# A change to a kernel

A Trainium2 kernel in raw Bass. Each change is traced through the code before it is run; then its result is given, and at the end why.

## The inputs

From the reference program:

~~~python
kernel_name = 'mk_adaln_d1_jaxref_r4_8c4886'
_drawn_inputs = setup_inputs
def setup_inputs(seed: int=0):
    np.random.seed(seed)
    _w = jnp.asarray
    def _L0_attn_setup():
        import jax, jax.numpy as jnp
        import numpy as np
        B, S, D = (4, 512, 256)
        key = jax.random.key(seed)
        k1, k2 = jax.random.split(key)
        x = jax.random.normal(k1, (B, S, D), dtype=jnp.float32)
        W = jax.random.normal(k2, (2 * D, D), dtype=jnp.float32) * 0.02
        return {'x': x, 'W': W}
    _L0_attn_in = _L0_attn_setup()
    def _L0_ffn_setup():
        import jax, jax.numpy as jnp
        import numpy as np
        H = 256
        I = 128
        E = 32
        TOP_K = 6
        N_GROUP = 8
        TOPK_GROUP = 4
        SCALE = 2.5
        N_SHARED = 2
        SI = I * N_SHARED
        B, S = (2, 256)
        key = jax.random.key(seed)
        ks = jax.random.split(key, 8)
        x = jax.random.normal(ks[0], (B, S, H), jnp.float32)
        gate_weight = jax.random.normal(ks[1], (E, H), jnp.float32) * 0.02
        e_score_correction_bias = jax.random.normal(ks[2], (E,), jnp.float32) * 0.01
        experts_gate_up = jax.random.normal(ks[3], (E, 2 * I, H), jnp.float32) * 0.02
        experts_down = jax.random.normal(ks[4], (E, H, I), jnp.float32) * 0.02
        shared_gate_w = jax.random.normal(ks[5], (SI, H), jnp.float32) * 0.02
        shared_up_w = jax.random.normal(ks[6], (SI, H), jnp.float32) * 0.02
        shared_down_w = jax.random.normal(ks[7], (H, SI), jnp.float32) * 0.02
        return {'x': x, 'gate_weight': gate_weight, 'e_score_correction_bias': e_score_correction_bias, 'experts_gate_up': experts_gate_up, 'experts_down': experts_down, 'shared_gate_w': shared_gate_w, 'shared_up_w': shared_up_w, 'shared_down_w': shared_down_w}
    _L0_ffn_in = _L0_ffn_setup()
    _L0_c = _w((lambda *s: np.random.randn(*s).astype(np.float32) * 0.05)(8, 256))
    _L0_wmod = _w((lambda *s: np.random.randn(*s).astype(np.float32) * 0.05)(256, 6 * 256) * 256 ** (-0.5))
    _d = {'L0_attn_x': _L0_attn_in['x'], 'L0_attn_W': _L0_attn_in['W'], 'L0_ffn_gate_weight': _L0_ffn_in['gate_weight'], 'L0_ffn_e_score_correction_bias': _L0_ffn_in['e_score_correction_bias'], 'L0_ffn_experts_gate_up': _L0_ffn_in['experts_gate_up'], 'L0_ffn_experts_down': _L0_ffn_in['experts_down'], 'L0_ffn_shared_gate_w': _L0_ffn_in['shared_gate_w'], 'L0_ffn_shared_up_w': _L0_ffn_in['shared_up_w'], 'L0_ffn_shared_down_w': _L0_ffn_in['shared_down_w'], 'L0_c': _L0_c, 'L0_wmod': _L0_wmod}
    _x0 = _d['L0_attn_x']
    _d['L0_attn_x'] = jax.random.normal(jax.random.fold_in(jax.random.key(seed), 1), (8, 512, 256), dtype=_x0.dtype)
    del _x0
    return _d
def setup_inputs(seed=0):
    import zlib
    import numpy as np
    out = dict(_drawn_inputs(seed))
    spreads = {}
    factors = {'L0_ffn_gate_weight': 8.0,
     'L0_ffn_e_score_correction_bias': 8.0,
     'L0_ffn_experts_gate_up': 8.0,
     'L0_ffn_experts_down': 8.0,
     'L0_ffn_shared_gate_w': 8.0,
     'L0_ffn_shared_up_w': 8.0,
     'L0_ffn_shared_down_w': 8.0}
    for name, (base, spread) in spreads.items():
        noise = np.random.default_rng([zlib.crc32(name.encode()), seed]).standard_normal(out[name].shape)
        drawn = base * np.exp(spread * noise) if base else spread * noise
        out[name] = jnp.asarray(drawn.astype(out[name].dtype))
    for name, factor in factors.items():
        out[name] = (out[name] * factor).astype(out[name].dtype)
    return out
~~~

## The kernel

This version passes the check below. Parts that the changes do not touch are left out, as marked.

~~~python
from contextlib import ExitStack
import concourse.bass as bass
from concourse import mybir
P = 128
ALU = mybir.AluOpType
ACT = mybir.ActivationFunctionType
AX = mybir.AxisListType
F32 = mybir.dt.float32
BF16 = mybir.dt.bfloat16
I32 = mybir.dt.int32
U32 = mybir.dt.uint32
I16 = mybir.dt.int16
LN_EPS = 1e-5
MIN_GATE = 0.25
MASKED = -1e30
NO_VALUE, CHOSEN = -3e38, -2e38
N_GROUP, TOPK_GROUP, TOP_K, ROUTE_SCALE = 8, 4, 6, 2.5
SA, CA, GA, SB, CB, GB = range(6)
RSQRT_SEED = 0x5F3759DF
NEWTON = 3
XG = 8
YT = 8
PE_ROWS = 4
def build_adaln_block(nc, x, wT, gateT, bias, guT, dnT, sguT, sdnT, cT, wmod, out):
    B, S, D = x.shape
    E = gateT.shape[1]
    I = dnT.shape[1]
    SI = sdnT.shape[0]
    KD = D // P
    KI = SI // P
    NT = S // P
    T = B * S
    NM = 6 * D
    EG = E // N_GROUP
    CAP = T + P
    ROWS = E * CAP + P
    DEST, WEIGHT, ROW = D, D + E // 2, D + E // 2 + E
    BLOCKS = T * TOP_K // P + E
    NH = -(-BLOCKS // P)
    SURE = ((B - 1) * S * TOP_K - E * (P - 1)) // P // XG * XG
    SLOTS = 2 * E + 1
    LAST_TABLE = 5
    assert NH == 2 and P <= SURE
    with ExitStack() as ctx:
        def sb(name, shape, dt=F32):
            return ctx.enter_context(nc.sbuf_tensor(name, shape, dt))
        def sem(name):
            return ctx.enter_context(nc.semaphore(name))
        xs = sb("xs", [P, B * NT, D])
# ... lines 50 to 57 left out
        earlier = sb("earlier", [P, P], BF16)
        ones_bf = sb("ones_bf", [P, P], BF16)
        before = sb("before", [P, N_GROUP, N_GROUP])
# ... lines 61 to 69 left out
        wT_s = early(KD * 2 * D).rearrange("p (k n) -> p k n", k=KD)
        normal_x = early(NT * D).rearrange("p (t d) -> p t d", t=NT)
# ... lines 72 to 84 left out
        st = sb("st", [P, 2 * NT, 6])
# ... lines 86 to 91 left out
        rows = [sb(f"rows{p}", [P, NT, ROW]) for p in (0, 1)]
        hT = sb("hT", [P, KD, S])
        KT = sb("KT", [P, KD, S])
        V = sb("V", [P, NT, D])
        h2T = sb("h2T", [P, KD, S])
# ... lines 97 to 100 left out
        sh = sb("sh", [P, KI, S])
# ... lines 102 to 150 left out
        gate_dram = nc.dram_tensor("gate_dram", [2, B, D], F32)
        sorted_dram = nc.dram_tensor("sorted_dram", [ROWS, ROW], F32)
        y_dram = nc.dram_tensor("y_dram", [T * TOP_K, D], F32)
        bank = [ctx.enter_context(nc.psum_tensor(f"bank{i}", [P, 512], F32)) for i in range(8)]
        gate_bank = bank[7]
        modT_bank = [bank[n][:, 0:2 * KD * B].rearrange("p (j k b) -> p j k b", j=2, k=KD) for n in (3, 5)]
        MODT = {SA: 0, CA: 1, SB: 2, CB: 3}
# ... lines 158 to 167 left out
        gates_ready = sem("gates_ready")
        gates_stored = sem("gates_stored")
        ga_loaded = sem("ga_loaded")
        h_returned = sem("h_returned")
        rows_returned = sem("rows_returned")
# ... lines 173 to 179 left out
        attend_steps = sem("attend_steps")
# ... lines 181 to 185 left out
        modT_ready = sem("modT_ready")
# ... lines 187 to 189 left out
        h_ready = sem("h_ready")
        h_turned = sem("h_turned")
        hT_ready = sem("hT_ready")
        kt_mm = sem("kt_mm")
        KT_ready = sem("KT_ready")
# ... lines 195 to 202 left out
        o_scaled = sem("o_scaled")
        x2_ready = sem("x2_ready")
        h2_ready = sem("h2_ready")
# ... lines 206 to 212 left out
        rank_read = sem("rank_read")
# ... lines 214 to 219 left out
        share_gated = sem("share_gated")
        share_added = sem("share_added")
# ... lines 222 to 247 left out
        def apart(eng):
            eng.sem_inc(waits_apart, 1)
        def run_batches(eng, front, attention):
            front(0, 0, 0)
            attention(0, 0, 0, False, True)
            attention(1, 0, 1, True, True)
            with eng.Fori(1, B // 2 - 1) as m:
                attention(2 * m, m, 0, True, True)
                attention(2 * m + 1, m, 1, True, True)
            attention(B - 2, B // 2 - 1, 0, True, True)
            attention(B - 1, B // 2 - 1, 1, True, False)
        def attended_in(i):
            return bank[7 if i < NT - 1 else 5]
        def turned_in(i):
            return bank[6 if i < NT - 1 else 4]
        def first_slot(b):
            return 0 if isinstance(b, int) and b == 0 else NT
        def chain(eng, steps, base):
            done = [0]
            def link(ins):
                done[0] += 1
                ins.then_inc(steps, 1)
                eng.wait_ge(steps, base + done[0])
            link.done = done
            return link
        def run_blocks(eng, stages, skew, begin_turn=None, later=None):
            deep = max(skew)
            def one(r, q, k):
                for stage, s in zip(stages, skew):
                    if isinstance(r, int) and not 0 <= r - s < BLOCKS:
                        continue
                    stage(r - s, q + (k - s) // XG, (k - s) % XG, k - s)
# ... lines 280 to 294 left out
        def tile_of(buf, b, i):
            return buf[:, bass.ds(NT * b + i, 1), :].rearrange("p a d -> p (a d)")
# ... lines 297 to 385 left out
        def _(pool):
# ... lines 387 to 415 left out
            def scatter(b, p, tiles, columns=range(TOP_K)):
                pool.wait_ge(pos_ready, b + 1)
                apart(pool)
                pool.wait_ge(h2_ready, 2 * (b + 1))
                apart(pool)
                for t in tiles:
                    for j in columns:
                        g.indirect_dma_start(
                            out=sorted_dram[:, :], out_offset=bass.IndirectOffsetOnAxis(
                                ap=pos[p][:, t, j:j + 1].bitcast(U32), axis=0),
                            in_=rows[p][:, t, :], in_offset=None).then_inc(scattered[p], 16)
            def add_share(b):
                pool.wait_ge(share_gated, b + 1)
                apart(pool)
                for c in range(NT // 2):
                    two = xs[:, bass.ds(NT * b + 2 * c, 2), :]
                    last = g.tensor_tensor(two, two, sh[:, c, :].rearrange("p (a d) -> p a d", a=2), ALU.add)
                last.then_inc(share_added, 1)
            def front(b, m, p):
                pass
            def attention(b, m, p, late, more):
                if not (isinstance(b, int) and b < 2):
                    scatter(b - 2, p, LATER)
                if late:
                    add_share(b - 1)
                    scatter(b - 1, 1 - p, SOONER)
            SOONER, LATER = range(NT - 1), range(NT - 1, NT)
            run_batches(pool, front, attention)
            scatter(B - 2, B % 2, LATER)
            add_share(B - 1)
            scatter(B - 1, (B - 1) % 2, range(NT // 2))
            def scatter_outputs(i, q, n, at):
                pool.wait_ge(dest_ready, i + 1)
                apart(pool)
                pool.wait_ge(y_ready, i + 1)
                apart(pool)
                g.indirect_dma_start(
# ... lines 453 to 460 left out
        def _(pe):
            mm = nc.tensor.matmul
            def turn_h(b, p):
                pe.wait_ge(front_normal, NT * b + NT)
                if isinstance(b, int) and b == 0:
                    turned_to = [bank[1], bank[4]]
                else:
                    turned_to = bank
                if not (isinstance(b, int) and b < 2):
                    pe.wait_ge(share_gated, b - 1)
                for k in range(KD):
                    for t in range(NT):
                        last = nc.tensor.transpose(turned_to[k][:, P * t:P * (t + 1)], normal_x[:, t, P * k:P * (k + 1)],
                                                   ident[:])
                    last.then_inc(h_turned, 1)
            pe.wait_ge(silu_c_steps, 3)
            def turned_modulation(n):
                for k in range(KD):
                    for kk in range(KD):
                        last = mm(modT_bank[MODT[n] // 2][:, MODT[n] % 2, k, :], wmod_s[:, kk, D * n + P * k:D * n + P * (k + 1)],
                                  silu_c[:, kk, :], start=(kk == 0), stop=(kk == KD - 1))
                return last
# ... lines 483 to 493 left out
            turned_modulation(SB)
            turned_modulation(CB).then_inc(modT_mm, 1)
            pe.wait_ge(w_loaded, 16 * 3)
            def front(b, m, p):
                if not (isinstance(b, int) and b == 0):
                    turn_h(b, p)
                pe.wait_ge(hT_ready, KD * b + KD)
                if not (isinstance(b, int) and b < 2):
                    pe.wait_ge(rank_read, b - 1)
                for c in range(KD):
                    for k in range(KD):
                        last = mm(bank[2 + c][:], wT_s[:, k, P * c:P * (c + 1)], hT[:, k, :],
                                  start=(k == 0), stop=(k == KD - 1))
                    last.then_inc(kt_mm, 1)
                for t in range(NT):
                    if t % 2 == 0:
                        pe.wait_ge(KT_ready, KD * b + t // 2 + 1)
                    for k in range(KD):
                        last = mm(bank[2 + t // 2][:, D * (t % 2):D * (t % 2 + 1)], hT[:, k, P * t:P * (t + 1)],
                                  wT_s[:, k, D:2 * D], start=(k == 0), stop=(k == KD - 1))
                    if t % 2 == 1:
                        last.then_inc(v_mm, 1)
            def back(source, bank_of, tiles):
                for t in tiles:
                    for k in range(KD):
                        at = D * (t % 2) + P * k
                        last = nc.tensor.transpose(bank_of[:, at:at + P], source[:, k, P * t:P * (t + 1)], ident[:])
                return last
            def back_h(b):
                back(hT, bank[6], range(0, 2)).then_inc(h_returned, 1)
                back(hT, bank[1], range(2, 4)).then_inc(h_returned, 1)
            def share(b, c):
                if c == 0:
                    pe.wait_ge(V_ready, 2 * (b + 1) + 2 if not (isinstance(b, int) and b == B - 1) else 2 * B)
                else:
                    pe.wait_ge(share_hidden, KI * b + c)
                for n in range(2):
                    if c == 0 and n == 1:
                        pe.wait_ge(h2_ready, 2 * b + 1)
                        back(h2T, bank[1], range(2, 4)).then_inc(rows_returned, 1)
                    for k in range(KD):
                        last = mm(bank[2 + n][:], sgu_s[:, k, SI * n + P * c:SI * n + P * (c + 1)], h2T[:, k, :],
                                  start=(k == 0), stop=(k == KD - 1))
                last.then_inc(share_mm, 1)
            def share_out(b):
                pe.wait_ge(share_hidden, KI * b + KI)
                pe.wait_ge(h2_ready, 2 * b + 2)
                for t in range(NT):
                    for c in range(KI):
                        last = mm(bank[t // 2][:, D * (t % 2):D * (t % 2 + 1)], sh[:, c, P * t:P * (t + 1)],
                                  sdn_s[:, c, :], start=(c == 0), stop=(c == KI - 1))
                last.then_inc(share_down, 1)
            def rank_of(b):
                pe.wait_ge(share_hidden, KI * b + KI)
                pe.wait_ge(sel_ready, b + 1)
                flat = sel[:].rearrange("p t e -> p (t e)")
                mm(bank[2][:, 0:NT * E], earlier[:], flat, start=True, stop=False, skip_group_check=True)
                for t in range(1, NT):
                    mm(bank[2][:, E * t:E * NT], ones_bf[:], flat[:, 0:E * (NT - t)], start=False, stop=(t == NT - 1),
                       skip_group_check=True)
                for t in range(NT):
                    last = mm(bank[3][:, 0:E], ones_bf[:], sel[:, t, :], start=(t == 0), stop=(t == NT - 1))
                last.then_inc(rank_mm, 1)
            def score(b, i):
                keys = P * (i + 1)
                for k in range(KD):
                    mm(bank[4 + i % 2][:, 0:keys], hT[:, k, P * i:P * (i + 1)], KT[:, k, 0:keys],
                       start=(k == 0), stop=False)
                mm(bank[4 + i % 2][:, P * i:keys], ident_bf[:], causal[:], start=False, stop=True
                   ).then_inc(scored, 1)
            def attention(b, m, p, late, more):
                def turn(i):
                    pe.wait_ge(probs_ready, NT * b + i + 1)
                    for j in range(i + 1):
                        last = nc.tensor.transpose(turned_in(i)[:, P * j:P * (j + 1)], probs[i % 2][:, P * j:P * (j + 1)],
                                                   ident[:])
                    last.then_inc(probs_turned, 1)
                def attend(i):
                    pe.wait_ge(pT_ready, NT * b + i + 1)
                    if i == 0:
                        pe.wait_ge(V_ready, 2 * b + 2)
                        if late:
                            pe.wait_ge(esig_ready, b)
                    elif i < NT - 1:
                        pe.wait_ge(o_scaled, NT * b + i)
                    for j in range(i + 1):
                        last = mm(attended_in(i)[:, 0:D], pT_s[i % 2][:, P * j:P * (j + 1)], V[:, j, :], start=(j == 0),
                                  stop=(j == i))
                    last.then_inc(attended, 1)
                if not late:
                    score(b, 0)
                    pe.wait_ge(modT_ready, 2)
                    score(b, 1)
                    back_h(b)
                    pe.wait_ge(h_ready, 2)
                if late:
                    if isinstance(b, int) and b == 1 or not isinstance(b, int) or b:
# ... lines 591 to 599 left out
                attend(1)
                if late:
                    rank_of(b - 1)
                    share_out(b - 1)
                turn(2)
                turn(3)
                attend(2)
                attend(3)
                if more:
                    front(b + 1, None, 1 - p)
                    score(b + 1, 0)
                    pe.wait_ge(o_scaled, NT * (b + 1))
                    score(b + 1, 1)
                    back_h(b + 1)
                pe.wait_ge(norm2_normal, NT * b + NT)
                if late and not more:
                    pe.wait_ge(share_gated, b)
                for k in range(KD):
                    if more and k == 1:
                        pe.wait_ge(h_ready, 2 * (b + 2))
                    for t in range(NT):
                        last = nc.tensor.transpose(bank[k][:, P * t:P * (t + 1)], normal_x[:, t, P * k:P * (k + 1)],
                                                   ident[:])
                    last.then_inc(h2_turned, 1)
                pe.wait_ge(h2T_ready, KD * b + KD)
                for t in range(NT):
                    for k in range(KD):
                        last = mm(bank[7][:, E * t:E * (t + 1)], h2T[:, k, P * t:P * (t + 1)], gateT_s[:, k, :],
                                  start=(k == 0), stop=(k == KD - 1))
                last.then_inc(logits_mm, 1)
                back(h2T, bank[1], range(0, 2)).then_inc(rows_returned, 1)
            run_batches(pe, front, attention)
            def turn_table(bank_of, columns):
                for c in columns:
                    for j, values in enumerate((table_e, table_r)):
                        at = P * (j * len(columns) + c - columns[0])
                        last = nc.tensor.transpose(bank_of[0:1, at:at + P], values[:, c:c + 1], ident[:])
                last.then_inc(table_turned, 1)
            pe.wait_ge(rank_read, B - 1)
            share(B - 1, 0)
            pe.wait_ge(table_ready, 1)
            turn_table(bank[6], range(NH))
            share(B - 1, 1)
            share_out(B - 1)
            rank_of(B - 1)
            pe.wait_ge(share_gated, B)
            pe.wait_ge(table_loaded, 1)
            pe.wait_ge(down_loaded, 16)
# ... lines 648 to 689 left out
        def _(act):
# ... lines 691 to 698 left out
            def normal_front(b, p):
# ... lines 700 to 707 left out
                normal(b, first_slot(b), front_normal)
            def normal_rows(b, p, m):
                act.wait_ge(stats_ready, b + 2)
                apart(act)
                normal(b, 0, norm2_normal)
            def return_h(b, p):
                if not (isinstance(b, int) and b < 2):
                    act.wait_ge(o_scaled, NT * (b - 1))
                for c, n in enumerate((6, 1)):
                    act.wait_ge(h_returned, 2 * b + c + 1)
                    copy(h[p][:, 2 * c:2 * c + 2, :].rearrange("p a d -> p (a d)"), bank[n][:]).then_inc(h_ready, 1)
            def return_rows(b, p, m, c):
                if c == 0 and not (isinstance(b, int) and b < 2):
                    act.wait_ge(scattered[p], 16 * NT * TOP_K * m)
                act.wait_ge(rows_returned, 2 * b + c + 1)
                copy(rows[p][:, 2 * c:2 * c + 2, 0:D], bank[1][:].rearrange("p (a d) -> p a d", a=2)
                     ).then_inc(h2_ready, 1)
            def modulate(out, source, b, k, scale, offset):
                one = lambda n: modT[:, MODT[n], k, bass.ds(b, 1)]
                return a(out, source, ACT.Identity, bias=one(offset), scale=one(scale))
            def front(b, m, p):
                if isinstance(b, int) and b == 0:
                    act.wait_ge(modT_ready, 1)
                for k in range(KD):
                    act.wait_ge(h_turned, KD * b + k + 1)
                    apart(act)
                    turned = [bank[1], bank[4]][k] if isinstance(b, int) and b == 0 else bank[k]
                    modulate(hT[:, k, :], turned[:], b, k, CA, SA).then_inc(hT_ready, 1)
                for c in range(KD):
                    act.wait_ge(kt_mm, KD * b + c + 1)
                    copy(KT[:, c, :], bank[2 + c][:]).then_inc(KT_ready, 1)
                for c in range(2):
                    act.wait_ge(v_mm, 2 * b + c + 1)
                    copy(V[:, 2 * c:2 * c + 2, :].rearrange("p a d -> p (a d)"), bank[2 + c][:]).then_inc(V_ready, 1)
                return_h(b, p)
                if not (isinstance(b, int) and b == 0):
                    normal_rows(b - 1, 1 - p, m if p == 1 else m - 1)
            def share(b, c):
                act.wait_ge(share_mm, KI * b + c + 1)
                a(th[:], bank[2][:], ACT.Tanh, scale=0.5).then_inc(tanh_ready, 1)
            def attention(b, m, p, late, more):
                def exps(i):
                    keys = P * (i + 1)
                    act.wait_ge(max_ready, NT * b + i + 1)
                    if i >= 2:
                        act.wait_ge(probs_turned, NT * b + i - 1)
                    a(probs[i % 2][:, 0:keys], bank[4 + i % 2][:, 0:keys], ACT.Exp, bias=negmax[:, i:i + 1],
                      accum_out=rowsum[:, i:i + 1]).then_inc(probs_ready, 1)
                def copy_turned(i):
                    act.wait_ge(probs_turned, NT * b + i + 1)
                    if i >= 2:
                        act.wait_ge(attended, NT * b + i - 1)
                    copy(pT_s[i % 2][:, 0:P * (i + 1)], turned_in(i)[:, 0:P * (i + 1)]).then_inc(pT_ready, 1)
                exps(0)
                exps(1)
                if late:
                    return_rows(b - 1, 1 - p, m if p == 1 else m - 1, 1)
                    share(b - 1, 0)
                copy_turned(0)
                exps(2)
                if late:
                    share(b - 1, 1)
                copy_turned(1)
                exps(3)
                if more:
                    normal_front(b + 1, 1 - p)
                copy_turned(2)
                copy_turned(3)
                if more:
                    front(b + 1, m + 1 if p == 1 else m, 1 - p)
                else:
                    normal_rows(b, p, m)
                if isinstance(b, int) and b == 0:
                    act.wait_ge(modT_ready, 2)
                for k in range(KD):
                    act.wait_ge(h2_turned, KD * b + k + 1)
                    apart(act)
                    modulate(h2T[:, k, :], bank[k][:], b, k, CB, SB).then_inc(h2T_ready, 1)
                act.wait_ge(logits_mm, b + 1)
                a(esig[:].rearrange("p t e -> p (t e)"), bank[7][:, 0:NT * E], ACT.Exp, scale=-1.0
                  ).then_inc(esig_ready, 1)
                return_rows(b, p, m, 0)
            normal_front(0, 0)
            run_batches(act, front, attention)
            return_rows(B - 1, (B - 1) % 2, (B - 1) // 2, 1)
            share(B - 1, 0)
            share(B - 1, 1)
            def copy_rows(i, q, n, at):
                act.wait_ge(xg_turned, i + 1)
                if not (isinstance(i, int) and i < 2):
                    act.wait_ge(gu_mm, i - 1)
                copy(xgT[n % 2], bank[n % 2][:, 0:D]).then_inc(xgT_ready, 1)
# ... lines 800 to 816 left out
        def _(dve):
# ... lines 818 to 821 left out
            link(v.reciprocal(sig_c[:], sig_c[:]))
            v.tensor_tensor(silu_c[:], sig_c[:], cT_s[:], ALU.mult).then_inc(silu_c_steps, 1)
            dve.wait_ge(consts_ready, 1)
            STAT_STEPS = 5 + 3 * NEWTON
            def statistics(k, elements):
                n = NT * len(elements)
                link = chain(dve, stat_steps, STAT_STEPS * k)
                for t in range(NT):
                    last = v.bn_stats(st[:, t, :], tile_of(xs, elements[0], t))
                link(last)
                apart(dve)
                if len(elements) > 1:
                    dve.wait_ge(sums_ahead, k + 1)
                    apart(dve)
                for t in range(n):
                    last = v.bn_aggr(mv[:, t, :], st[:, t, :])
                link(last)
                y, var = rs_y[:, 0:n], rs_v[:, 0:n]
                link(v.tensor_scalar(var, mv[:, 0:n, 1], LN_EPS, None, ALU.add))
                link(v.tensor_scalar(rs_i[:, 0:n], var.bitcast(I32), 1, None, ALU.logical_shift_right))
                link(v.tensor_scalar(y.bitcast(I32), rs_i[:, 0:n], -1.0, float(RSQRT_SEED), ALU.mult, ALU.add))
                for step in range(NEWTON):
                    link(v.tensor_tensor(rs_a[:, 0:n], y, y, ALU.mult))
                    link(v.scalar_tensor_tensor(out=rs_b[:, 0:n], in0=rs_a[:, 0:n], scalar=-0.5, in1=var,
                                                op0=ALU.mult, op1=ALU.mult))
                    link(v.scalar_tensor_tensor(out=y, in0=rs_b[:, 0:n], scalar=1.5, in1=y,
                                                op0=ALU.add, op1=ALU.mult))
                assert link.done[0] == STAT_STEPS, link.done
                v.scalar_tensor_tensor(out=shift[:, 0:n], in0=mv[:, 0:n, 0], scalar=-1.0, in1=y, op0=ALU.mult,
                                       op1=ALU.mult).then_inc(stats_ready, 1)
            def sum_ahead(b):
                for t in range(NT):
                    last = v.bn_stats(st[:, NT + t, :], tile_of(xs, b, t))
                last.then_inc(sums_ahead, 1)
            def turned_modulation(half):
                dve.wait_ge(modT_mm, half + 1)
                v.tensor_copy(modT[:, 2 * half], modT_bank[half][:, 0])
                v.tensor_scalar(modT[:, 2 * half + 1], modT_bank[half][:, 1], 1.0, None, ALU.add
                                ).then_inc(modT_ready, 1)
            def front(b, m, p):
                turned_modulation(1)
                link = chain(dve, gate_steps, 0)
                dve.wait_ge(gate_mm, 1)
                link(v.tensor_scalar(sign, gate_bank[0:B, :], 0.0, 2.0, ALU.is_ge, ALU.mult))
                link(v.scalar_tensor_tensor(out=gates, in0=sign, scalar=1.0, in1=gate_bank[0:B, :], op0=ALU.subtract,
                                            op1=ALU.mult))
                link(v.tensor_scalar(gates, gates, MIN_GATE, None, ALU.max))
                v.scalar_tensor_tensor(out=gates, in0=sign, scalar=1.0, in1=gates, op0=ALU.subtract, op1=ALU.mult
                                       ).then_inc(gates_ready, 1)
            CHOOSE = 9
# ... lines 872 to 895 left out
            SELECT = 4
# ... lines 897 to 911 left out
            def read_ranks(b):
                dve.wait_ge(rank_mm, b + 1)
                v.tensor_tensor(sfc[:], bank[2][:, 0:NT * E].rearrange("p (t e) -> p t e", t=NT),
                                base[:].rearrange("p (a e) -> p a e", a=1).to_broadcast([P, NT, E]), ALU.add
                                ).then_inc(rank_steps, 1)
                dve.wait_ge(rank_steps, b + 1)
                v.tensor_tensor(base[:], base[:], bank[3][:, 0:E], ALU.add).then_inc(rank_read, 1)
            PLACE = 6
            def place(b, p):
                link = chain(dve, place_steps, PLACE * b)
                flat = lambda tile: tile[:].rearrange("p t e -> p (t e)")
                per_token = lambda tile: tile[:].rearrange("p (t a) -> p t a", a=1).to_broadcast([P, NT, E])
                v.tensor_tensor_scan(flat(chosen_so_far), flat(sel), flat(sel), 0.0, ALU.add, ALU.max)
                v.scalar_tensor_tensor(out=place_of[:], in0=sfc[:], scalar=1.0, in1=sel[:], op0=ALU.add, op1=ALU.mult)
                link(v.tensor_tensor(weight[:], sel[:], scores[:], ALU.mult))
                link(v.tensor_reduce(tsum[:], weight[:], AX.X, ALU.add))
                link(v.tensor_scalar(tsum[:], tsum[:], 1e-20, None, ALU.add))
                v.tensor_tensor(rows[p][:, :, DEST:WEIGHT].bitcast(I16), chosen_so_far[:], per_token(dest0), ALU.add)
                apart(dve)
                for t in range(NT):
                    last = v.max(p8[:, t, :], place_of[:, t, :])
                link(last)
                link(v.reciprocal(tsum[:], tsum[:]))
                link(v.scalar_tensor_tensor(out=rows[p][:, :, WEIGHT:ROW], in0=weight[:], scalar=ROUTE_SCALE,
                                            in1=per_token(tsum), op0=ALU.mult, op1=ALU.mult))
                assert link.done[0] == PLACE, link.done
                v.tensor_scalar(dest0[:], dest0[:], float(S * TOP_K), None, ALU.add)
                v.tensor_scalar(pos[p][:], p8[:, :, 0:TOP_K], -1.0, None, ALU.add).then_inc(pos_ready, 1)
            def share(b, c):
                dve.wait_ge(tanh_ready, KI * b + c + 1)
                if c == 0 and not (isinstance(b, int) and b == 0):
                    dve.wait_ge(share_added, b)
                    apart(dve)
                v.scalar_tensor_tensor(out=th[:], in0=th[:], scalar=1.0, in1=bank[2][:], op0=ALU.add, op1=ALU.mult
                                       ).then_inc(share_steps, 1)
                dve.wait_ge(share_steps, KI * b + c + 1)
                v.scalar_tensor_tensor(out=sh[:, c, :], in0=th[:], scalar=0.5, in1=bank[3][:], op0=ALU.mult,
                                       op1=ALU.mult).then_inc(share_hidden, 1)
            def gate_share(b):
                dve.wait_ge(share_down, b + 1)
                gb = tile_of(gb_all, 0, b).rearrange("p (a d) -> p a d", a=1).to_broadcast([P, 2, D])
                halves = [sh[:, c, :].rearrange("p (a d) -> p a d", a=2) for c in range(NT // 2)]
                for c in range(NT // 2):
                    last = v.tensor_tensor(halves[c], bank[c][:].rearrange("p (a d) -> p a d", a=2), gb, ALU.mult)
                last.then_inc(share_gated, 1)
            def attention(b, m, p, late, more):
                def row_max(b, i):
                    dve.wait_ge(scored, NT * b + i + 1)
                    v.tensor_reduce(negmax[:, i:i + 1], bank[4 + i % 2][:, 0:P * (i + 1)], AX.X, ALU.max, negate=True
                                    ).then_inc(max_ready, 1)
                steps = chain(dve, attend_steps, 2 * NT * b)
                def output(i):
                    if i % 2 == 0:
                        dve.wait_ge(h_ready, 2 * b + i // 2 + 1)
                        apart(dve)
                    dve.wait_ge(attended, NT * b + i + 1)
                    steps(v.reciprocal(rinv[:, i:i + 1], rowsum[:, i:i + 1]))
                    v.scalar_tensor_tensor(out=t1, in0=attended_in(i)[:, 0:D], scalar=rinv[:, i:i + 1], in1=h[p][:, i, :],
                                           op0=ALU.mult, op1=ALU.add).then_inc(o_scaled, 1)
                    dve.wait_ge(o_scaled, NT * b + i + 1)
                    steps(v.tensor_tensor(t2[i % 2], t1, tile_of(ga_all, 0, b), ALU.mult))
                    v.tensor_tensor(tile_of(xs, b, i), tile_of(xs, b, i), t2[i % 2], ALU.add).then_inc(x2_ready, 1)
                if late:
                    choose_groups(b - 1)
                    share(b - 1, 0)
                    choose_experts(b - 1, 1 - p)
                else:
                    row_max(b, 0)
                    row_max(b, 1)
                row_max(b, 2)
                if isinstance(b, int) and b == 0:
                    dve.wait_ge(ga_loaded, 16)
                    apart(dve)
                output(0)
                if late:
                    share(b - 1, 1)
                row_max(b, 3)
                output(1)
                if late:
                    read_ranks(b - 1)
                if late:
                    gate_share(b - 1)
                output(2)
                if not (isinstance(b, int) and (b == 0 or b >= B - 2)):
                    sum_ahead(b + 2)
                output(3)
                if isinstance(b, int) and b == 0:
                    dve.wait_ge(gb_loaded, 16)
                    apart(dve)
                    dve.wait_ge(x_rest_loaded, 16 * (B - 2))
                    apart(dve)
                    sum_ahead(2)
                dve.wait_ge(x2_ready, NT * b + NT)
                apart(dve)
                dve.wait_ge(front_normal, NT * (b + 2) if more else NT * B)
                apart(dve)
                if late:
                    dve.wait_ge(norm2_normal, NT * b)
                    apart(dve)
                statistics(b + 1, [b] if isinstance(b, int) and b >= B - 2 else [b, b + 2])
                if more:
                    row_max(b + 1, 0)
                    row_max(b + 1, 1)
                if late:
                    place(b - 1, 1 - p)
            for q in (0, 1):
                dve.wait_ge(x_loaded[q], 16)
                apart(dve)
            sum_ahead(1)
# ... lines 1021 to 1024 left out
            def blocks_of_experts(rounding, out):
                table_link(v.tensor_tensor(rows_of[:], base[:], area[:], ALU.subtract))
                table_link(v.tensor_scalar(blocks_i[:], rows_of[:], float(rounding), None, ALU.add))
                table_link(v.tensor_scalar(blocks_i[:], blocks_i[:], P.bit_length() - 1, None,
                                           ALU.logical_shift_right))
                table_link(v.tensor_copy(out[:], blocks_i[:]))
# ... lines 1031 to 1071 left out
            read_ranks(B - 1)
            dve.wait_ge(rank_read, B)
            v.tensor_copy(base_i[:], base[:]).then_inc(base_ready, 1)
            gate_share(B - 1)
            place(B - 1, (B - 1) % 2)
            blocks_of_experts(P - 1, blocks_f)
            table_link(v.tensor_tensor(rest[:], blocks_f[:], full[:], ALU.subtract))
            running_sum(rest[:], cum[:, E:2 * E])
            table_link(v.tensor_tensor(cum_ex[:], cum[:, E:2 * E], rest[:], ALU.subtract))
# ... lines 1081 to 1134 left out
def kernel(**inputs):
# ... lines 1136 to 1150 left out
    args = [nc.dram_tensor(k, a.shape, mb.dt.from_np(a.dtype), kind="ExternalInput").ap() for k, a in arrays.items()]
    out = nc.dram_tensor("out", f["L0_attn_x"].shape, mb.dt.float32, kind="ExternalOutput").ap()
# ... lines 1153 to 1156 left out
~~~

## The check

Each version is built for the chip and then run in the instruction-level simulator with its race detector on. The run must end, and the outputs must be finite and agree with the reference within bounds. A version can fail by a data race, a semaphore race, a deadlock, NaN or inf, wrong values, a read of memory that it has not written, or a refusal by the build. The simulator fills memory that was never written with NaN and refuses most reads of bytes that still belong to an earlier tile. The race detector takes semaphore waits and drains, with what follows from them, as order. Queue order serves between TensorE's matmuls and transposes, except in the row-tile case below; on another engine it does not order a compute instruction's write after an earlier compute instruction's read, whatever the distance. It also counts as data races, when nothing orders them, two engines on one PSUM bank and 32-partition quadrant, reads included; two matmuls from different row tiles of one tiling mode into one bank and quadrant; and two Pool instructions in which different Q7 cores both read or both write the same 16 partitions, the cores being counted from each operand's start partition. A wait on an engine's compute instruction covers its earlier compute instructions. Most reads of SBUF or PSUM bytes last written under another tensor's name are refused, padding included.

## Change 1, to the kernel above

~~~diff
--- before.py
+++ after.py
@@ -424,25 +424,16 @@
                             out=sorted_dram[:, :], out_offset=bass.IndirectOffsetOnAxis(
                                 ap=pos[p][:, t, j:j + 1].bitcast(U32), axis=0),
                             in_=rows[p][:, t, :], in_offset=None).then_inc(scattered[p], 16)
-            def add_share(b):
-                pool.wait_ge(share_gated, b + 1)
-                apart(pool)
-                for c in range(NT // 2):
-                    two = xs[:, bass.ds(NT * b + 2 * c, 2), :]
-                    last = g.tensor_tensor(two, two, sh[:, c, :].rearrange("p (a d) -> p a d", a=2), ALU.add)
-                last.then_inc(share_added, 1)
             def front(b, m, p):
                 pass
             def attention(b, m, p, late, more):
                 if not (isinstance(b, int) and b < 2):
                     scatter(b - 2, p, LATER)
                 if late:
-                    add_share(b - 1)
                     scatter(b - 1, 1 - p, SOONER)
             SOONER, LATER = range(NT - 1), range(NT - 1, NT)
             run_batches(pool, front, attention)
             scatter(B - 2, B % 2, LATER)
-            add_share(B - 1)
             scatter(B - 1, (B - 1) % 2, range(NT // 2))
             def scatter_outputs(i, q, n, at):
                 pool.wait_ge(dest_ready, i + 1)
@@ -462,15 +453,11 @@
             mm = nc.tensor.matmul
             def turn_h(b, p):
                 pe.wait_ge(front_normal, NT * b + NT)
-                if isinstance(b, int) and b == 0:
-                    turned_to = [bank[1], bank[4]]
-                else:
-                    turned_to = bank
                 if not (isinstance(b, int) and b < 2):
-                    pe.wait_ge(share_gated, b - 1)
+                    pe.wait_ge(h2_ready, 2 * (b - 1))
                 for k in range(KD):
                     for t in range(NT):
-                        last = nc.tensor.transpose(turned_to[k][:, P * t:P * (t + 1)], normal_x[:, t, P * k:P * (k + 1)],
+                        last = nc.tensor.transpose(bank[k][:, P * t:P * (t + 1)], normal_x[:, t, P * k:P * (k + 1)],
                                                    ident[:])
                     last.then_inc(h_turned, 1)
             pe.wait_ge(silu_c_steps, 3)
@@ -494,25 +481,25 @@
             turned_modulation(SB)
             turned_modulation(CB).then_inc(modT_mm, 1)
             pe.wait_ge(w_loaded, 16 * 3)
-            def front(b, m, p):
-                if not (isinstance(b, int) and b == 0):
-                    turn_h(b, p)
+            def keys(b):
                 pe.wait_ge(hT_ready, KD * b + KD)
-                if not (isinstance(b, int) and b < 2):
-                    pe.wait_ge(rank_read, b - 1)
                 for c in range(KD):
                     for k in range(KD):
-                        last = mm(bank[2 + c][:], wT_s[:, k, P * c:P * (c + 1)], hT[:, k, :],
+                        last = mm(bank[c][:], wT_s[:, k, P * c:P * (c + 1)], hT[:, k, :],
                                   start=(k == 0), stop=(k == KD - 1))
                     last.then_inc(kt_mm, 1)
+            def values(b):
+                if not (isinstance(b, int) and b < 2):
+                    pe.wait_ge(share_gated, b - 1)
                 for t in range(NT):
-                    if t % 2 == 0:
-                        pe.wait_ge(KT_ready, KD * b + t // 2 + 1)
                     for k in range(KD):
                         last = mm(bank[2 + t // 2][:, D * (t % 2):D * (t % 2 + 1)], hT[:, k, P * t:P * (t + 1)],
                                   wT_s[:, k, D:2 * D], start=(k == 0), stop=(k == KD - 1))
                     if t % 2 == 1:
                         last.then_inc(v_mm, 1)
+            def front(b, m, p):
+                keys(b)
+                values(b)
             def back(source, bank_of, tiles):
                 for t in tiles:
                     for k in range(KD):
@@ -521,26 +508,26 @@
                 return last
             def back_h(b):
                 back(hT, bank[6], range(0, 2)).then_inc(h_returned, 1)
-                back(hT, bank[1], range(2, 4)).then_inc(h_returned, 1)
+                back(hT, bank[7], range(2, 4)).then_inc(h_returned, 1)
+            def back_rows(b):
+                back(h2T, bank[0], range(0, 2)).then_inc(rows_returned, 1)
+                back(h2T, bank[1], range(2, 4)).then_inc(rows_returned, 1)
             def share(b, c):
                 if c == 0:
                     pe.wait_ge(V_ready, 2 * (b + 1) + 2 if not (isinstance(b, int) and b == B - 1) else 2 * B)
                 else:
                     pe.wait_ge(share_hidden, KI * b + c)
                 for n in range(2):
-                    if c == 0 and n == 1:
-                        pe.wait_ge(h2_ready, 2 * b + 1)
-                        back(h2T, bank[1], range(2, 4)).then_inc(rows_returned, 1)
                     for k in range(KD):
                         last = mm(bank[2 + n][:], sgu_s[:, k, SI * n + P * c:SI * n + P * (c + 1)], h2T[:, k, :],
                                   start=(k == 0), stop=(k == KD - 1))
                 last.then_inc(share_mm, 1)
             def share_out(b):
                 pe.wait_ge(share_hidden, KI * b + KI)
-                pe.wait_ge(h2_ready, 2 * b + 2)
+                pe.wait_ge(rank_read, b + 1)
                 for t in range(NT):
                     for c in range(KI):
-                        last = mm(bank[t // 2][:, D * (t % 2):D * (t % 2 + 1)], sh[:, c, P * t:P * (t + 1)],
+                        last = mm(bank[2 + t // 2][:, D * (t % 2):D * (t % 2 + 1)], sh[:, c, P * t:P * (t + 1)],
                                   sdn_s[:, c, :], start=(c == 0), stop=(c == KI - 1))
                 last.then_inc(share_down, 1)
             def rank_of(b):
@@ -581,9 +568,11 @@
                                   stop=(j == i))
                     last.then_inc(attended, 1)
                 if not late:
+                    pe.wait_ge(KT_ready, KD)
                     score(b, 0)
                     pe.wait_ge(modT_ready, 2)
                     score(b, 1)
+                    pe.wait_ge(gates_ready, 1)
                     back_h(b)
                     pe.wait_ge(h_ready, 2)
                 if late:
@@ -600,34 +589,37 @@
                 attend(1)
                 if late:
                     rank_of(b - 1)
-                    share_out(b - 1)
                 turn(2)
                 turn(3)
                 attend(2)
                 attend(3)
                 if more:
-                    front(b + 1, None, 1 - p)
+                    turn_h(b + 1, 1 - p)
+                if late:
+                    share_out(b - 1)
+                if more:
+                    keys(b + 1)
+                    back_h(b + 1)
+                    pe.wait_ge(KT_ready, KD * (b + 2))
                     score(b + 1, 0)
                     pe.wait_ge(o_scaled, NT * (b + 1))
                     score(b + 1, 1)
-                    back_h(b + 1)
                 pe.wait_ge(norm2_normal, NT * b + NT)
-                if late and not more:
-                    pe.wait_ge(share_gated, b)
                 for k in range(KD):
-                    if more and k == 1:
-                        pe.wait_ge(h_ready, 2 * (b + 2))
                     for t in range(NT):
                         last = nc.tensor.transpose(bank[k][:, P * t:P * (t + 1)], normal_x[:, t, P * k:P * (k + 1)],
                                                    ident[:])
                     last.then_inc(h2_turned, 1)
+                if more:
+                    values(b + 1)
+                    pe.wait_ge(h_ready, 2 * (b + 2))
                 pe.wait_ge(h2T_ready, KD * b + KD)
                 for t in range(NT):
                     for k in range(KD):
                         last = mm(bank[7][:, E * t:E * (t + 1)], h2T[:, k, P * t:P * (t + 1)], gateT_s[:, k, :],
                                   start=(k == 0), stop=(k == KD - 1))
                 last.then_inc(logits_mm, 1)
-                back(h2T, bank[1], range(0, 2)).then_inc(rows_returned, 1)
+                back_rows(b)
             run_batches(pe, front, attention)
             def turn_table(bank_of, columns):
                 for c in columns:
@@ -640,8 +632,8 @@
             pe.wait_ge(table_ready, 1)
             turn_table(bank[6], range(NH))
             share(B - 1, 1)
+            rank_of(B - 1)
             share_out(B - 1)
-            rank_of(B - 1)
             pe.wait_ge(share_gated, B)
             pe.wait_ge(table_loaded, 1)
             pe.wait_ge(down_loaded, 16)
@@ -713,35 +705,36 @@
             def return_h(b, p):
                 if not (isinstance(b, int) and b < 2):
                     act.wait_ge(o_scaled, NT * (b - 1))
-                for c, n in enumerate((6, 1)):
+                for c, n in enumerate((6, 7)):
                     act.wait_ge(h_returned, 2 * b + c + 1)
                     copy(h[p][:, 2 * c:2 * c + 2, :].rearrange("p a d -> p (a d)"), bank[n][:]).then_inc(h_ready, 1)
-            def return_rows(b, p, m, c):
-                if c == 0 and not (isinstance(b, int) and b < 2):
+            def return_rows(b, p, m):
+                if not (isinstance(b, int) and b < 2):
                     act.wait_ge(scattered[p], 16 * NT * TOP_K * m)
-                act.wait_ge(rows_returned, 2 * b + c + 1)
-                copy(rows[p][:, 2 * c:2 * c + 2, 0:D], bank[1][:].rearrange("p (a d) -> p a d", a=2)
-                     ).then_inc(h2_ready, 1)
+                for c in range(2):
+                    act.wait_ge(rows_returned, 2 * b + c + 1)
+                    copy(rows[p][:, 2 * c:2 * c + 2, 0:D], bank[c][:].rearrange("p (a d) -> p a d", a=2)
+                         ).then_inc(h2_ready, 1)
             def modulate(out, source, b, k, scale, offset):
                 one = lambda n: modT[:, MODT[n], k, bass.ds(b, 1)]
                 return a(out, source, ACT.Identity, bias=one(offset), scale=one(scale))
-            def front(b, m, p):
-                if isinstance(b, int) and b == 0:
-                    act.wait_ge(modT_ready, 1)
+            def copy_keys(b):
                 for k in range(KD):
                     act.wait_ge(h_turned, KD * b + k + 1)
                     apart(act)
-                    turned = [bank[1], bank[4]][k] if isinstance(b, int) and b == 0 else bank[k]
-                    modulate(hT[:, k, :], turned[:], b, k, CA, SA).then_inc(hT_ready, 1)
+                    modulate(hT[:, k, :], bank[k][:], b, k, CA, SA).then_inc(hT_ready, 1)
                 for c in range(KD):
                     act.wait_ge(kt_mm, KD * b + c + 1)
-                    copy(KT[:, c, :], bank[2 + c][:]).then_inc(KT_ready, 1)
+                    copy(KT[:, c, :], bank[c][:]).then_inc(KT_ready, 1)
+            def copy_values(b):
                 for c in range(2):
                     act.wait_ge(v_mm, 2 * b + c + 1)
                     copy(V[:, 2 * c:2 * c + 2, :].rearrange("p a d -> p (a d)"), bank[2 + c][:]).then_inc(V_ready, 1)
+            def front(b, m, p):
+                act.wait_ge(modT_ready, 1)
+                copy_keys(b)
+                copy_values(b)
                 return_h(b, p)
-                if not (isinstance(b, int) and b == 0):
-                    normal_rows(b - 1, 1 - p, m if p == 1 else m - 1)
             def share(b, c):
                 act.wait_ge(share_mm, KI * b + c + 1)
                 a(th[:], bank[2][:], ACT.Tanh, scale=0.5).then_inc(tanh_ready, 1)
@@ -761,7 +754,6 @@
                 exps(0)
                 exps(1)
                 if late:
-                    return_rows(b - 1, 1 - p, m if p == 1 else m - 1, 1)
                     share(b - 1, 0)
                 copy_turned(0)
                 exps(2)
@@ -774,22 +766,23 @@
                 copy_turned(2)
                 copy_turned(3)
                 if more:
-                    front(b + 1, m + 1 if p == 1 else m, 1 - p)
-                else:
-                    normal_rows(b, p, m)
+                    copy_keys(b + 1)
+                    return_h(b + 1, 1 - p)
+                normal_rows(b, p, m)
                 if isinstance(b, int) and b == 0:
                     act.wait_ge(modT_ready, 2)
                 for k in range(KD):
                     act.wait_ge(h2_turned, KD * b + k + 1)
                     apart(act)
                     modulate(h2T[:, k, :], bank[k][:], b, k, CB, SB).then_inc(h2T_ready, 1)
+                if more:
+                    copy_values(b + 1)
                 act.wait_ge(logits_mm, b + 1)
                 a(esig[:].rearrange("p t e -> p (t e)"), bank[7][:, 0:NT * E], ACT.Exp, scale=-1.0
                   ).then_inc(esig_ready, 1)
-                return_rows(b, p, m, 0)
+                return_rows(b, p, m)
             normal_front(0, 0)
             run_batches(act, front, attention)
-            return_rows(B - 1, (B - 1) % 2, (B - 1) // 2, 1)
             share(B - 1, 0)
             share(B - 1, 1)
             def copy_rows(i, q, n, at):
@@ -823,12 +816,14 @@
             v.tensor_tensor(silu_c[:], sig_c[:], cT_s[:], ALU.mult).then_inc(silu_c_steps, 1)
             dve.wait_ge(consts_ready, 1)
             STAT_STEPS = 5 + 3 * NEWTON
-            def statistics(k, elements):
+            def sums(b, tiles):
+                for t in tiles:
+                    last = v.bn_stats(st[:, t, :], tile_of(xs, b, t))
+                return last
+            def statistics(k, elements, tiles=range(NT)):
                 n = NT * len(elements)
                 link = chain(dve, stat_steps, STAT_STEPS * k)
-                for t in range(NT):
-                    last = v.bn_stats(st[:, t, :], tile_of(xs, elements[0], t))
-                link(last)
+                link(sums(elements[0], tiles))
                 apart(dve)
                 if len(elements) > 1:
                     dve.wait_ge(sums_ahead, k + 1)
@@ -952,8 +947,15 @@
                 gb = tile_of(gb_all, 0, b).rearrange("p (a d) -> p a d", a=1).to_broadcast([P, 2, D])
                 halves = [sh[:, c, :].rearrange("p (a d) -> p a d", a=2) for c in range(NT // 2)]
                 for c in range(NT // 2):
-                    last = v.tensor_tensor(halves[c], bank[c][:].rearrange("p (a d) -> p a d", a=2), gb, ALU.mult)
+                    last = v.tensor_tensor(halves[c], bank[2 + c][:].rearrange("p (a d) -> p a d", a=2), gb, ALU.mult)
                 last.then_inc(share_gated, 1)
+            def add_share(b):
+                dve.wait_ge(share_gated, b + 1)
+                apart(dve)
+                for c in range(NT // 2):
+                    two = xs[:, bass.ds(NT * b + 2 * c, 2), :]
+                    last = v.tensor_tensor(two, two, sh[:, c, :].rearrange("p (a d) -> p a d", a=2), ALU.add)
+                last.then_inc(share_added, 1)
             def attention(b, m, p, late, more):
                 def row_max(b, i):
                     dve.wait_ge(scored, NT * b + i + 1)
@@ -989,11 +991,12 @@
                 output(1)
                 if late:
                     read_ranks(b - 1)
-                if late:
-                    gate_share(b - 1)
-                output(2)
                 if not (isinstance(b, int) and (b == 0 or b >= B - 2)):
                     sum_ahead(b + 2)
+                output(2)
+                dve.wait_ge(x2_ready, NT * b + 2)
+                apart(dve)
+                sums(b, range(0, 2))
                 output(3)
                 if isinstance(b, int) and b == 0:
                     dve.wait_ge(gb_loaded, 16)
@@ -1008,12 +1011,15 @@
                 if late:
                     dve.wait_ge(norm2_normal, NT * b)
                     apart(dve)
-                statistics(b + 1, [b] if isinstance(b, int) and b >= B - 2 else [b, b + 2])
+                statistics(b + 1, [b] if isinstance(b, int) and b >= B - 2 else [b, b + 2], range(2, NT))
+                if late:
+                    gate_share(b - 1)
                 if more:
                     row_max(b + 1, 0)
                     row_max(b + 1, 1)
                 if late:
                     place(b - 1, 1 - p)
+                    add_share(b - 1)
             for q in (0, 1):
                 dve.wait_ge(x_loaded[q], 16)
                 apart(dve)
@@ -1074,6 +1080,7 @@
             v.tensor_copy(base_i[:], base[:]).then_inc(base_ready, 1)
             gate_share(B - 1)
             place(B - 1, (B - 1) % 2)
+            add_share(B - 1)
             blocks_of_experts(P - 1, blocks_f)
             table_link(v.tensor_tensor(rest[:], blocks_f[:], full[:], ALU.subtract))
             running_sum(rest[:], cum[:, E:2 * E])
~~~

### Trace

1. The diff, in order.
- Pool: `add_share` removed with its `share_gated` waits; `xs`, `sh`, `share_added` affected.
- PE `turn_h`: always banks 0 and 1, with a wait on `h2_ready` instead of `share_gated`.
- PE `front`: split into `keys` (banks 0, 1) and `values` (banks 2, 3, waiting on `share_gated`); the `rank_read` and inner `KT_ready` waits go.
- PE `back_h`: second half moves from bank 1 to bank 7. New `back_rows` uses banks 0 and 1.
- PE `share`: loses the row transposes. `share_out` moves to banks 2 and 3 behind `rank_read`.
- PE `attention`: the first batch gains `KT_ready` and `gates_ready` waits. Later `turn_h`, `share_out`, `keys`, `back_h` come before the scores, and `values` after the h2 transposes.
- PE tail: `rank_of` before `share_out`.
- ACT: `return_h` reads banks 6 and 7, `return_rows` reads banks 0 and 1, `front` is split, and `normal_rows` and `copy_values` are reordered.
- DVE: `sums` of tiles 0 and 1 early, `gate_share` after the statistics and from banks 2 and 3, `add_share` on DVE.

2. `add_share` on DVE. In attention(b), `gate_share(b - 1)` brings `share_gated` to b, and `add_share(b - 1)` waits for b. ACT's last read of `xs` for b-1 is `normal_rows(b - 1)`, covered by `dve.wait_ge(norm2_normal, NT * b)`. The next write of `sh` is in `share(b, 0)` during attention(b+1), which waits `share_added` at b. For b-1=0 that is 1, as incremented. For B-1, `share_down` already follows `norm2_normal` = 4B through PE. The operands are SBUF fp32 and legal on VectorE. These orders are explicit.

3. Early sums. After output(2), `dve.wait_ge(x2_ready, NT * b + 2)` covers `xs` tiles 0 and 1. Their `st` slots 0 and 1 were last read by the previous `bn_aggr`, whose `link` waited. The link after tiles 2 and 3 also covers the early pair. `sum_ahead(b + 2)` has counts 1, 2, 3 before statistics 0, 1, 2, which match `k + 1`. Nothing is left open here.

4. First batch. `turn_h(0)` fills banks 0 and 1; ACT modulates them, and `hT_ready` = 2 precedes `keys(0)` in the same banks. `values(0)` touches bank 3, which held modulation 0; ACT waited `modT_ready` 1 before producing `hT_ready`, so DVE had read it. `back_h(0)` now writes bank 7, the gate bank; `pe.wait_ge(gates_ready, 1)` follows both DVE reads. `score(0, 1)` in bank 5 waits `modT_ready` 2. The call of `turn_h(0)` is in an omitted stretch, and its neighbours are not guessed at.

5. Banks 0 and 1 later. `turn_h(b + 1)` for b=1 waits `h2_ready` 2, the two copies of `return_rows(0)`. For b=0, `KT_ready` 2 covers the earlier copies. `keys(b + 1)` follows `hT_ready` 2(b+2). With `more`, the h2 transposes follow `KT_ready` 2(b+2), waited before the score. `back_rows(b)` follows `h2T_ready`. Each handover has its wait.

6. Banks 2 and 3. `rank_of(b - 1)` waits `share_hidden` 2b. `share_out(b - 1)` waits `rank_read` b. `values(b + 1)` waits `share_gated` b. The next `share(b, 0)` waits `V_ready` 2b+4. The chain is closed at b=1, at a middle b and at B-1.

7. Bank 6 in `back_h(b + 1)`. `turned_in(2)` is bank 6, read by ACT in `copy_turned(2)`. `attend(2)` waits `pT_ready` 4b+3, so PE has seen that copy complete. Bank 4, used by `turned_in(3)`, is rewritten by `score(b + 1, 0)` after `attend(3)` waited `pT_ready` 4b+4.

8. Bank 7 in `back_h(b + 1)`. `attended_in(i)` gives `bank[7 if i < NT - 1 else 5]`, so `attend(2)` writes bank 7. DVE's output(2) reads it in `in0=attended_in(i)[:, 0:D]` and increments `o_scaled` to 4b+3. Which wait makes PE see 4b+3 before `back(hT, bank[7], range(2, 4))`? The new order is attend(2), attend(3), `turn_h(b + 1)`, `share_out`, `keys(b + 1)`, `back_h(b + 1)`, score 0, and only then `pe.wait_ge(o_scaled, NT * (b + 1))`. The wait that would serve stands after the write.

9. Indirect paths, with b=0. attend(3) waits only `pT_ready` 4; its `elif i < NT - 1` is false. `turn_h(1)` waits `front_normal` 8. ACT calls `normal_front(1)` before `copy_turned(2)`, while output(2) needs attend(2), which needs `copy_turned(2)`. The omitted body of `normal_front` therefore cannot wait for output(2) without a cycle. `keys(1)` waits `hT_ready` 4; its ACT producer waits `h_turned`, after `copy_turned(3)`, which waits `attended` 2. None depends on output(2). There is no `share_out` when b=0. `return_h` comes after PE's transposes and cannot order them.

10. Middle trip, b=2. `share_out(1)` adds `rank_read` 2. DVE issues `read_ranks(1)` after output(1) but before `sum_ahead(4)` and output(2), so it covers `o_scaled` 10, not 11. `h2_ready` 4 belongs to older rows. `share_hidden` 4 precedes output(1). The gap remains. At b=B-1, `more` is false and `back_h` does not run; logits in bank 7 follow `norm2_normal`, which follows the statistics and output(2).

11. Consequence. PE transposes into all 512 columns of bank 7 on 128 partitions while DVE may still be reading columns 0 to 255. The Trainium skill's PSUM page says that a TensorE write and a VectorE read of one bank and quadrant together raise a collision, and the hardware does not arbitrate. If PE wins entirely, output(2) scales h values instead of attention.

12. Remaining progress. PE's `share_out` needs `rank_read` b, which DVE issues without needing later PE work. Statistics need `front_normal`, produced before the last two copies. `values` needs `gate_share`, which needs the earlier `share_out`. ACT's `return_h` needs `back_h`, already issued. `return_rows` needs scatters of b-2, whose positions were placed one attention earlier. No cycle appears.

13. Weighing. The unordered pair in bank 7 exists from attention(0) through every trip with `more`, independent of timing, and first arises before the routing work. Wrong values would depend on the schedule. The forecast is a data race between DVE's output(2) read and PE's `back_h(b + 1)` write.

Verdict before the run: it fails with a data race (chance of passing: 5 in 100).

### Result

The version failed with a data race.

~~~text
PsumBankConflict: PSUM bank conflict (core 0): PE WRITE(bank7) and the earlier DVE READ(bank7) both use PSUM bank 7, partitions 0-31, and nothing orders them: the earlier instruction is DVE instruction #54 and engine PE is only synchronized with DVE instructions through #50.
Prior Instruction I-4576 : DVE TensorScalarPtr wait:S[attend_steps]>=5 out=[dt.float32@dn_s_set+3072:[[8192, 128], [1, 256]]] in=[dt.float32@bank7_set:[[512, 128], [1, 256]], dt.float32@rinv_set+2:[[4, 128], [1, 1]], dt.float32@h0_set+512:[[1024, 128], [1, 256]]] op0=AluOpType.mult reverse0=False op1=AluOpType.add reverse1=False apply_transpose=False is_tensor_scalar_addr=False is_scalar_tensor_tensor=True is_tensor_tensor_scan=False negate_second_output=False  update:S[o_scaled]++1
Current Instruction I-1597 :  PE Matmult out=[dt.float32@bank7_set:[[512, 128], [1, 128]]] in=[dt.float32@ident_set:[[128, 128], [1, 128]], dt.float32@hT_set+256:[[1024, 128], [1, 128]]] start_tensor_calc=True stop_tensor_calc=True is_transpose=True tile_size=(128, 128) tile_position=(0, 0) 
~~~

## Trying a fix

Step 8 found it: DVE #54 is `output(2)` of batch 0, and PE knows DVE only through #50. `back_h(b + 1)` needs `o_scaled` 4b+3. Likewise the tail's `share(B - 1, 0)` overwrites banks 2 and 3 without waiting for `gate_share(B - 2)`, contrary to step 6.

~~~diff
--- before.py
+++ after.py
@@ -600,4 +600,5 @@
                 if more:
                     keys(b + 1)
+                    pe.wait_ge(o_scaled, NT * b + NT - 1)
                     back_h(b + 1)
                     pe.wait_ge(KT_ready, KD * (b + 2))
@@ -629,4 +630,5 @@
                 last.then_inc(table_turned, 1)
             pe.wait_ge(rank_read, B - 1)
+            pe.wait_ge(share_gated, B - 1)
             share(B - 1, 0)
             pe.wait_ge(table_ready, 1)
~~~

The first wait orders `output(2)` before bank 7 is rewritten; `output(2)` needs only `attend(2)`, already issued, so no cycle arises. The second orders the last in-loop `gate_share` before the tail; its `share_down` is already issued too. Later increments follow the counted ones or the wait, so neither adds a semaphore race. The main risk is another fault in the reordering, perhaps involving left-out lines. Chance of passing: 82 in 100.

The patched version passed the check.

The run confirms that both waits together build and end cleanly; the patched version was not run on a chip. The patch cures the race in bank 7, waiting for three of four `o_scaled` counts. The `share_gated` hunk was not tested alone, so its need is not proven by a run. It gives up PE's freedom to start `back_h(b + 1)` or the tail's `share` earlier. The forecast's "`output(2)` needs only `attend(2)`" is false: DVE also waits `h_ready` 2b+2 and, when `late`, `rank_mm` b, all owed to work issued before the new wait.

## Why change 1 failed

The rule for bank 7 is in the check and in the Trainium skill's PSUM page: a TensorE write and a VectorE read of one bank and quadrant must be ordered. Before the change this half of `back_h` used bank 1 and stood after `pe.wait_ge(o_scaled, NT * (b + 1))`.

The same rule governs banks 2 and 3 in the tail. Before the change `gate_share` read banks 0 and 1 ahead of the statistics, and the last batch had `pe.wait_ge(share_gated, b)`. The change moved the read and removed that wait. This second conflict follows from the printed lines; no run reported it.

A chip could be harmed too: the page gives `PSUM_COLLISION` and wrong data when the two accesses overlap, and a PE write landing first in bank 7 would replace the attention values.

The trace in hindsight. The forecast before the first run was right. Step 8 decided it, and steps 9 and 10 closed the indirect paths. Step 9 infers something about the left-out `normal_front` body by a cycle argument; the message bears out the missing order for b=0.

Step 6 is false: "The chain is closed at b=1, at a middle b and at B-1." At B-1 `values` does not run. The tail `share(B - 1, 0)` waits `V_ready` 2B and, just before it, `rank_read` B-1. `read_ranks(B - 2)` stands before `gate_share(B - 2)`, which reads banks 2 and 3 after `statistics(B, ...)`, so `norm2_normal` 4B does not cover it either. The last `values`, for B-1, waited only `share_gated` B-2. The patched version adds `pe.wait_ge(share_gated, B - 1)`. That wait covers the earlier `read_ranks` as well, so the `rank_read` wait in front of it is now redundant.

To carry over. When a PSUM write changes bank or moves earlier on its engine, or a reader moves later on its own, find the wait covering the bank's last reader at each new position. Check the peeled tail after the loop separately, where waits inside conditional calls such as `values` are missing.
